# A change to a kernel

A Trainium2 kernel in raw Bass. Each change is traced through the code before it is run; then its result is given, and at the end why.

## The inputs

The reference program's inputs, by name, type and shape:

~~~text
x: float32 [12500, 64]
src: int32 [400000]
dst: int32 [400000]
edge_attr_16: float32 [400000, 16]
edge_type_16: int32 [400000]
L0_gnn_weight: float32 [16, 64, 64]
L1_gnn_W_l: float32 [64, 64]
L1_gnn_b_l: float32 [64]
L1_gnn_W_r: float32 [64, 64]
L1_gnn_W_e: float32 [16, 64]
L1_gnn_b_e: float32 [64]
~~~

## The kernel

This version passes the check below. Parts that the changes do not touch are left out, as marked.

~~~python
from contextlib import ExitStack
import concourse.bass as bass
from concourse import mybir
ALU = mybir.AluOpType
ACT = mybir.ActivationFunctionType
AX = mybir.AxisListType.X
F32 = mybir.dt.float32
I32 = mybir.dt.int32
U32 = mybir.dt.uint32
BF16 = mybir.dt.bfloat16
P = 128
G = 5
NG = 5
K = G * NG
WIN = 128
TB = 7
EPS = 1e-5
WD = 2
GRAIN = 16
WU = 2
WINS = 16
def gnn_two_layers(nc, x, src, dst, edge_attr, edge_type, w_rel, w_l, b_l, w_r, w_e, b_e, out):
    N, D = x.shape
    E = src.shape[0]
    R = w_rel.shape[0]
    A = edge_attr.shape[1]
    S = E // (P * K)
    NT = -(-N // P)
    NN = NT * P
    FULL = N // P
    PART = N - FULL * P
    WB = P // WD
    UB = WB // WU
    NP = NT // 2
    HW = NT * WD
    RUNS = E // GRAIN
    NODE_BITS = (N - 1).bit_length()
# ... lines 38 to 44 stand in the diff
    NB = NT // TB
    CNT = D
    M0 = D + 1 + A
    HALF = R * D // 2
    assert S * P * K == E and NB * TB == NT and NB % 2 == 0 and HALF == 512
    assert FULL == NT - 1 and S <= P and WIN == P and NT % 2 == 0 and WD == 2 and 2 * NODE_BITS < 32
    FP, FR = 125, RUNS // 125
    HC = 5
    assert FP * FR == RUNS and FR % (2 * HC) == 0
    HOLD = TB * P
    ROOM = HOLD + 3 * P
    DRIFT = P
    PER = N // S
    assert PER * S == N
    ready = [min(S, -(-(HOLD * (n + 1) + DRIFT) // PER)) for n in range(NB)]
    batch_of = [min(n for n in range(NB) if s < ready[n]) for s in range(S)]
    shift_at = [ready[n] * NG + 1 for n in range(NB)]
    def unit_slot(b, u):
        return ((b + 2) * UB + u) * SLOTS // UNITS
    units_at = [[(b, u) for b in range(-2, NT) for u in range(UB) if unit_slot(b, u) == c] for c in range(SLOTS)]
    full_at = [unit_slot(b, UB - 1) for b in range(NT)]
    turn_at = [unit_slot(2 * m - 1, UB - 1) - 1 for m in range(NP)]
    runs_at = [NG] + [unit_slot(2 * m - 2, RUNS_AT) for m in range(1, NP)]
    taken = set(turn_at) | {c + 1 for c in turn_at}
    mid_at = []
    for n in range(NB):
        def free_from(c, more):
            while any(c + i in taken for i in range(more + 1)):
                c += 1
            return c
        at = {"x1a": free_from(shift_at[n] + 1, 1)}
        at["x1b"] = free_from(at["x1a"] + 2, 1)
        at["sq"] = at["x1b"] + 2
        at["std"] = at["sq"] + 1
        at["norm"] = at["std"] + 1
        at["h"] = at["norm"] + 1
        at["hTa"] = free_from(at["h"] + 1, 1)
        at["hTb"] = free_from(at["hTa"] + 2, 1)
        at["pend"] = at["hTb"] + 2
        at["basea"] = free_from(at["hTb"] + 2, 2)
        at["baseb"] = free_from(at["basea"] + 3, 2)
        at["split"] = at["baseb"] + 3
        at["done"] = at["split"] + 2
        mid_at.append(at)
    bank_uses = sorted([(turn_at[m], "turn", m) for m in range(NP)]
                       + [(mid_at[n][k], k, n) for n in range(NB) for k in ("x1a", "x1b", "hTa", "hTb", "basea", "baseb")])
    bank_use = {(k, i): order for order, (c, k, i) in enumerate(bank_uses)}
    LAST = mid_at[NB - 1]["done"]
    early = [sum(mid_at[n]["done"] <= full_at[b] + 1 for n in range(NB)) for b in range(NT)]
    first_early = min(b for b in range(NT) if early[b])
    assert all(early[b] for b in range(first_early, NT)) and max(early) < NB
# ... lines 96 to 101 stand in the diff
    early_mult = {}
    for c in range(LAST):
# ... lines 104 to 110 stand in the diff
                    mults.append({"b": b, "t0": 0, "at": 0, "t1": early[b] * TB, "early": True})
                    early_mult[b] = len(mults) - 1
                else:
                    known = sum(mid_at[n]["done"] <= c for n in range(NB)) * TB
                    least = 3 * TB if c < SLOTS - 65 else 2 * TB if c < SLOTS - 20 else TB
                    can = [b for b in range(HEAD_WHOLE, NT) if c >= full_at[b] + STORE_SLOTS + LOAD_SLOTS
                           and c > mid_at[b // TB]["split"] and (b < first_early or b in early_mult)
                           and known - done[b] >= least]
                    if not can or not ROOM_SB * NG + LOAD_SLOTS <= c < SLOTS - AHEAD - 2:
                        break
                    b = max(can, key=lambda b: (min(known - done[b], MOST_TILES), -b))
                    mults.append({"b": b, "t0": done[b], "at": done[b], "t1": min(known, done[b] + MOST_TILES),
                                  "early": False})
            m = mults[-1]
            n = min(left, m["t1"] - m["at"])
            mults_at[c].append((len(mults) - 1, m["at"], m["at"] + n))
            left -= n
            m["at"] += n
            if m["at"] == m["t1"]:
# ... lines 130 to 136 stand in the diff
    late_load_at = [[] for c in range(SLOTS)]
    for c in range(LAST):
        for k, t0, t1 in mults_at[c]:
            for t in range(t0, t1):
                if (k, t) in late_piece:
                    late_load_at[c - LOAD_SLOTS].append(late_piece[k, t])
    PIECE = NT // 2
    LATE = (NB - 1) * TB
    cuts = [[c for c in (done[b], PIECE, LATE if b < HEAD else NT) if c >= done[b]] for b in range(NT)]
    pieces = [(b, t0, t1) for b in range(HEAD) for t0, t1 in zip(cuts[b], cuts[b][1:]) if t0 < t1]
    N_HEAD = len(pieces)
# ... lines 148 to 154 stand in the diff
    runs = nc.dram_tensor("edge_runs", (RUNS, P), I32, kind="Internal").ap()
    counts = [nc.dram_tensor(f"counts{h}", (NT // 2 * P, NT * P), BF16, kind="Internal").ap() for h in range(2)]
    with ExitStack() as ctx:
        def sb(name, shape, dt=F32):
            return ctx.enter_context(nc.sbuf_tensor(name, shape, dt))
        def sem(name):
            return ctx.enter_context(nc.semaphore(name))
        SUMC = NN + WIN
        arena = sb("arena", [P, 2 * SUMC + 3 * NT * D // 2])
        sum0, sum1, work = arena[:, 0:SUMC], arena[:, SUMC:2 * SUMC], arena[:, 2 * SUMC:]
        x_sb = sb("x_sb", [P, NT, D])
        idx, rel, last = (work[:, i * S * K:(i + 1) * S * K].rearrange("p (s k) -> p s k", k=K) for i in range(3))
        idx = idx.bitcast(I32)
        packed = rel.bitcast(I32)
        y3 = work[:, :].bitcast(BF16).rearrange("p (t c) -> p t c", t=NT)
        msg = sb("msg", [P, K, M0])
        onehot = sb("onehot", [P, K, WIN])
        attr = sb("attr", [P, K, A])
        istage = sb("istage", [P, K], I32)
        iota_i = sb("iota_i", [P, WIN], I32)
        iota_c = sb("iota_c", [P, 1], I32)
        iota = sb("iota", [P, WIN])
        iota_w = sb("iota_w", [P, WIN])
        icol = sb("icol", [P, 1])
        ident = sb("ident", [P, P])
        upper = sb("upper", [P, P])
        nxt = sb("nxt", [P, S], I32)
        mnp = attr[:, :, :].rearrange("p k a -> p (k a)")[:, 0:S]
        mxp = attr[:, :, :].rearrange("p k a -> p (k a)")[:, S:2 * S]
        first_b = sb("first_b", [P, S])
        col = sb("col", [P, 8])
        coli = sb("coli", [P, 4], I32)
        steps = sb("steps", [1, S, 4], I32)
        wrel = sb("wrel", [P, R, D])
        wcomb = sb("wcomb", [P, 2, D])
        bl = sb("bl", [P, D])
        eps = sb("eps", [P, 1])
        ones = sb("ones", [P, P])
        stat = sb("stat", [P, 2, 3, TB])
        WIN_F = (P + HW) // 2
        MID = 3 * TB * D
        IN_BATCH = 11
        batch = sb("batch", [P, MID + IN_BATCH * WIN_F])
        cen, sqr, hb = (batch[:, i * 2 * TB * D:(i + 1) * 2 * TB * D].rearrange("p (b t d) -> p b t d", b=2, t=TB)
                        for i in range(3))
        mcen, msqr, mhb = (batch[:, i * TB * D:(i + 1) * TB * D].rearrange("p (t d) -> p t d", t=TB) for i in range(3))
        red = batch[:, 0:4 * D].rearrange("p (b d) -> p b d", b=4)
        inv_cnt = sb("inv_cnt", [P, NT])
        bidx = sb("bidx", [P, NP + 1], I32)
        bstage = sb("bstage", [P, 1], I32)
        wbase = sb("wbase", [P, 1])
        iota_h = sb("iota_h", [P, HW], BF16)
        hist = sb("hist", [P, NP])
        tot = sb("tot", [NP, P])
        bad = sb("bad", [P, 4])
        flag = sb("flag", [1, 1], I32)
        dst_i = sum0[:, 0:S * K].bitcast(I32).rearrange("p (s k) -> p s k", k=K)
        typ_i = sum0[:, S * K:2 * S * K].bitcast(I32).rearrange("p (s k) -> p s k", k=K)
        tbuf = sum1[:, 0:TB * R * D].rearrange("p (b h c) -> p b h c", b=TB, h=2)
        o = TB * R * D
        dst_f = sum1[0:FP, o:o + E // FP].bitcast(I32).rearrange("p (c g) -> p c g", g=GRAIN)
        o += E // FP
        fcol_i = sum1[0:FP, o:o + 2 * FR].bitcast(I32).rearrange("p (q c) -> p q c", q=2)
        fcol = sum1[0:FP, o + 2 * FR:o + 3 * FR].bitcast(BF16).rearrange("p (q c) -> p q c", q=2)
        msg_flat = msg[:, :, :].rearrange("p k m -> p (k m)")
        oh_flat = onehot[:, :, :].rearrange("p k w -> p (k w)")
        cols1 = oh_flat[:, 0:2 * TB * P].rearrange("p (b t n) -> p b t n", b=2, t=TB)
        hTs = cols1
        o = TB * R * D
        o += 4 * R * D // 2
        twice = sum1[:, o:o + 2 * TB * P].rearrange("p (b t q d) -> p b t q d", b=2, t=TB, q=2)
# ... lines 226 to 242 left out
        pend = arena[:, o:o + NT * 3 * D // 2].rearrange("p (t c) -> p t c", t=NT)[:, :, 0:D]
        o += NT * 3 * D // 2
        IN_ARENA = WINS - IN_BATCH
        assert o + IN_ARENA * WIN_F <= 2 * SUMC
# ... lines 247 to 252 left out
        places = [work[:, i * PIECE * P // 2:(i + 1) * PIECE * P // 2].bitcast(BF16) for i in range(WORK_PLACES)]
        places += [cblk_f[:, h, i * PIECE * P:(i + 1) * PIECE * P] for h in range(2) for i in range(2)]
        ps = ctx.enter_context(nc.psum_tensor("ps", [P, 8, 512], F32))
# ... lines 256 to 304 left out
        FB = family("mid", NORM + ["cols", "sumT", "x1", "cnt", "inv", "h", "hT", "back", "sign", "bias", "base",
                                   "y", "yhi", "xbase", "res1", "ymid", "ylow", "bank", "evicted", "mean", "pend"])
# ... lines 307 to 309 left out
        FE = family("mult", ["done", "parts", "piece", "res"])
# ... lines 311 to 314 left out
        cloaded = [sem(f"cloaded{q}") for q in range(PLACES)]
# ... lines 316 to 318 left out
        got = [[sem(f"got{n}_{g}") for g in range(NG)] for n in range(2)]
        block = ctx.enter_context(nc.Block())
        xv, outv = (v[0:FULL * P, :].rearrange("(t p) d -> p t d", p=P) for v in (x, out))
        t0v = table0.rearrange("(t p r) d -> p t (r d)", p=P, r=R)
        t1v = table1.rearrange("(t p) d -> p t d", p=P)
        attrv = edge_attr.rearrange("(s p k) a -> s p (k a)", p=P, k=K)
        MOST = S * -(-N // WIN)
        def edges(v):
            return v.rearrange("(s p k) -> p s k", p=P, k=K)
        def n_from(n, least):
            return not isinstance(n, int) or n >= least
        def before_end(n, ahead):
            return not isinstance(n, int) or n + ahead < NB
        def is_dense(eng):
            return eng.value_load(flag[0:1, 0:1], min_val=0, max_val=1)
        def for_steps(eng, body, before=None, need_first=False):
            with eng.Fori(0, S) as s:
                t0 = eng.value_load(steps[0:1, bass.ds(s, 1), 0], min_val=0, max_val=MOST)
                t1 = eng.value_load(steps[0:1, bass.ds(s, 1), 1], min_val=1, max_val=MOST)
                first = None
                if need_first:
                    first = eng.value_load(steps[0:1, bass.ds(s, 1), 2], min_val=0, max_val=N - 1)
                if before:
                    before(s, t0)
                with eng.Fori(t0, t1) as t:
                    body(s, t, t0, first)
        def batches(eng, body):
            for n in range(2):
                body(n, n)
            with eng.Fori(1, NB // 2 - 1) as i:
                body(i * 2, 0)
                body(i * 2 + 1, 1)
            for n in range(NB - 2, NB):
                body(n, n % 2)
        def counts_of(b, t0, t1):
            return counts[b % 2][b // 2 * P:(b // 2 + 1) * P, t0 * P:t1 * P]
        def stores_of(b):
            return b // 2 * 16
        def added(s):
            return 1 + s + 2 * batch_of[s]
        def summed(n):
            return 1 + ready[n] + 2 * n
        def bank_free(eng, kind, i):
            if bank_use[kind, i] > 0:
                eng.wait_ge(FB["evicted"], bank_use[kind, i])
        def bank_full(eng, kind, i):
            eng.wait_ge(FB["bank"], bank_use[kind, i] + 1)
        def bank_evicted(eng, kind, i):
            eng.wait_ge(FB["evicted"], bank_use[kind, i] + 1)
        def has_pend(n):
            return (n + 1) * TB > first_early
        def pends(n):
            return sum(has_pend(i) for i in range(n + 1))
        def half_tiles(h):
            return (0, BANK_TILES) if h == "a" else (BANK_TILES, TB)
        def sum_cols(n, r0, r1, t0, t1):
            return sums2[n % 2][r0:r1, t0 * P:t1 * P]
        def bank_cols(r, t0, t1, c0, c1):
            return ps[0:r, 7, :].rearrange("p (t c) -> p t c", c=P)[:, 0:t1 - t0, c0:c1]
        def slots(v, s, g):
            return v[:, bass.ds(s, 1), g * G:g * G + G].rearrange("p s k -> p (s k)")
        def tiles(v, n):
            return v[:, bass.ds(n * TB, TB), :]
        def node_cols(v, r0, r1, n):
            return v[r0:r1, bass.ds(n * TB * P, TB * P)].rearrange("r (t p) -> r t p", p=P)
        def tile_cols(b, h, c):
            return ps[:, 4 * b + 2 * h:4 * b + 2 * h + 2, :].rearrange("p q c -> p (q c)")[:, 0:TB * P].rearrange(
                "p (t c) -> p t c", c=P)[:, :, 0:c]
        def spread(v):
            return v.unsqueeze(2).broadcast_to([P, TB, D])
        def unit_cols(b, u):
# ... lines 390 to 396 stand in the diff
                eng.wait_ge(FE["done"], k + 1)
            else:
                eng.wait_ge(FE["piece"], i + 1 - sum(j < k for j in late_mults))
        def tail_bank(b):
            return ps[:, TAIL_BANKS[b % len(TAIL_BANKS)], 0:3 * D]
        def gather_group(pool, ly, got, table, t, g):
            pool.wait_ge(ly["staged"], t * NG + (g + 1))
            pool.nop(nofuse=True)
            for k in range(g * G, g * G + G):
                pool.indirect_dma_start(
                    msg[:, k, 0:D], None, table,
                    bass.IndirectOffsetOnAxis(ap=istage[:, k:k + 1].bitcast(U32), axis=0)).then_inc(got[g], 16)
        def product_group(pe, ly, got, rows, t, g, bank=0, attr_by_act=False):
            pe.wait_ge(got[g], (t + 1) * (16 * G))
            pe.wait_ge(ly["oh"], t * NG + (g + 1))
            if attr_by_act:
                pe.wait_ge(ly["attr_used"], t * NG + (g + 2))
            for k in range(g * G, g * G + G):
                mm = pe.matmul(ps[0:rows, bank, 0:WIN], msg[:, k, 0:rows], onehot[:, k, :],
                               start=(k == 0), stop=(k == K - 1))
            mm.then_inc(ly["free"], 1)
        def stage_group(ly, s, t, g, eng, copy):
            eng.wait_ge(ly["free"], t * NG + (g + 1))
            copy(istage[:, g * G:g * G + G], slots(idx, s, g)).then_inc(ly["staged"], 1)
        def window_group(dve, ly, rows, s, t, g, attr_by_act=False):
            dve.wait_ge(ly["free"], t * NG + (g + 1))
            if rows > D and not attr_by_act:
                if g == 0:
                    dve.wait_ge(ly["attr"], (t + 1) * 16)
                nc.vector.tensor_tensor(
                    msg[:, g * G:g * G + G, D + 1:M0], attr[:, g * G:g * G + G, :],
                    slots(last, s, g).unsqueeze(2).broadcast_to([P, G, A]), ALU.mult).then_inc(ly["attr_used"], 1)
            for k in range(g * G, g * G + G):
                where = rel[:, bass.ds(s, 1), k:k + 1].rearrange("p s k -> p (s k)")
                ins = nc.vector.tensor_scalar(onehot[:, k, :], iota_w[:, :], where, None, ALU.is_equal)
            ins.then_inc(ly["oh"], 1)
        def add_window(dve, ly, sums, rows, t, at, bank=0):
            dve.wait_ge(ly["free"], t * NG + 2 * NG)
            dve.wait_ge(ly["acc"], t + 1)
            acc = sums[0:rows, bass.ds(at, WIN)]
            nc.vector.tensor_tensor(acc, acc, ps[0:rows, bank, 0:WIN], ALU.add).then_inc(ly["acc"], 1)
        def windows(dve, ly, sums, rows):
            def before(s, t0):
                dve.wait_ge(ly["win"], t0 + (s + 1))
                nc.vector.tensor_copy(iota_w[:, :], iota[:, :]).then_inc(ly["win"], 1)
            def step(s, t, t0, first):
                dve.wait_ge(ly["win"], t + (s + 2))
                for g in range(NG):
                    stage_group(ly, s, t, g, dve, nc.vector.tensor_copy)
                    window_group(dve, ly, rows, s, t, g)
                dve.wait_ge(ly["oh"], t * NG + NG)
                nc.vector.tensor_scalar(iota_w[:, :], iota_w[:, :], float(WIN), None, ALU.add).then_inc(ly["win"], 1)
                add_window(dve, ly, sums, rows, t, window_of(t, t0, first))
            for_steps(dve, step, before, need_first=True)
        FIND_STEPS, MARK_STEPS, BEFORE_STEPS = 9, 7, 2
        edge0 = col[:, 5:6]
        def find_count(s, t, each, k):
            return t * each + (s + 2) * BEFORE_STEPS + k
        def to_superblocks(dve, own, each, clear):
            nc.vector.memset(clear, 0.0).then_inc(own, 1)
            nc.vector.tensor_scalar(edge0, icol[:, :], float(K), float(-P * K), ALU.mult, ALU.add).then_inc(own, 1)
            def before(s, t0):
                dve.wait_ge(own, find_count(s, t0, each, -BEFORE_STEPS))
                nc.vector.tensor_copy(iota_w[:, :], iota[:, :]).then_inc(own, 1)
                nc.vector.tensor_scalar(edge0, edge0, float(P * K), None, ALU.add).then_inc(own, 1)
            return before
        def window_edges(dve, own, each, s, t):
            dve.wait_ge(own, find_count(s, t, each, 0))
            nc.vector.tensor_tensor(
                onehot[:, :, :], iota_w[:, :].unsqueeze(1).broadcast_to([P, K, WIN]),
                rel[:, bass.ds(s, 1), :].rearrange("p s k -> p (s k)").unsqueeze(2).broadcast_to([P, K, WIN]),
# ... lines 468 to 631 left out
        def _(sp):
# ... lines 633 to 664 left out
            def load_piece(i):
                b, t0, t1 = pieces[i]
                if i < WORK_PLACES:
# ... lines 668 to 671 left out
                elif i < PLACES:
                    h = (i - WORK_PLACES) // 2
                    sp.wait_ge(cstored[h], NT // 2 * 16)
                    sp.wait_ge(FE["done"], early_mult[NT - 2 + h] + 1)
                else:
                    sp.wait_ge(FT["piece"], i - PLACES + 1)
                sp.dma_start(places[i % PLACES][:, 0:(t1 - t0) * P],
                             counts_of(b, t0, t1)).then_inc(cloaded[i % PLACES], 16)
            def load_room(i):
                k, t0 = late_pieces[i]
                b, t1 = mults[k]["b"], min(t0 + ROOM_TILES, mults[k]["t1"])
# ... lines 683 to 691 left out
            with sp.If(dense > 0):
                for c in range(-NG, SLOTS):
                    if c % NG == 1 and c // NG + 1 < S:
                        load_attr(c // NG + 1, c // NG + 1)
                    if c in full_at:
                        store_counts(full_at.index(c))
# ... lines 698 to 700 left out
                    if c == SLOTS - AHEAD:
                        for i in range(WORK_PLACES):
                            load_piece(i)
                for i in range(WORK_PLACES, len(pieces)):
# ... lines 705 to 717 left out
        def _(act):
# ... lines 719 to 754 left out
            def write_unit(b, u):
                h = b % 2
                if u == 0 and b >= 2:
                    act.wait_ge(cstored[h], stores_of(b))
                    if b - 2 >= first_early:
                        act.wait_ge(FE["done"], early_mult[b - 2] + 1)
                act.wait_ge(FU["done"], b * UB + (u + 1))
                nc.scalar.copy(
                    cblk[:, h, :, u * WU * WD:(u + 1) * WU * WD].rearrange("p t (w d) -> p w t d", d=WD),
# ... lines 764 to 779 left out
            def take_y_half(n, half):
# ... lines 781 to 783 left out
                if has_pend(n):
                    act.wait_ge(FB["pend"], pends(n))
# ... lines 786 to 788 left out
            def mid_slot(c):
                for n in range(NB):
                    at = mid_at[n]
# ... lines 792 to 803 left out
            with act.If(dense > 0):
# ... lines 805 to 808 left out
                for c in range(LAST):
# ... lines 810 to 862 left out
        def _(pe):
            def hist_step(c, q, first=False, end=False):
                pe.wait_ge(s_hoh, c + 1)
                for k in range(HC):
                    mm = pe.matmul(ps[:, 7, 0:NP], hoh[:, q, k, 0:P], hoh[:, q, k, P:P + NP],
                                   start=(k == 0 and first), stop=(k == HC - 1 and end))
# ... lines 869 to 876 left out
            hist_step(HS - 1, 1, end=True)
# ... lines 878 to 897 left out
                for t in range(TB):
                    if n_from(n, 1) or t >= 2:
                        pe.wait_ge(FA["actout"], n * TB + (t - 1))
                        pe.wait_ge(FA["dveout"], n * TB + (t - 1))
                    for q in range(2):
                        bank, half = ps[:, 4 + 2 * ((h + t) % 2) + q, :], slice(q * HALF, (q + 1) * HALF)
                        mm = pe.matmul(bank, hTs[q * D:(q + 1) * D, h, t, :], wrel_flat[q * D:(q + 1) * D, half],
                                       start=True, stop=True)
                    mm.then_inc(FA["rows"], 1)
            def table_batch(n, h):
                pe.wait_ge(FA["norm"], n + 1)
                if n_from(n, 2):
                    pe.wait_ge(FA["relu"], n - 1)
                pe.nop(nofuse=True)
                for t in range(TB):
                    mm = pe.transpose(tile_cols(0, h, P)[:, t, :], twice[:, h, t].rearrange("p q d -> p (q d)"),
                                      ident[:, :])
                mm.then_inc(FA["hT"], 1)
                if n_from(n, 1):
                    rel_rows(n - 1, 1 - h)
            batches(pe, table_batch)
            rel_rows(NB - 1, 1)
            dense = is_dense(pe)
            def count_unit(b, u):
                pe.wait_ge(FU["onehots"], b * UB + (u + 1))
                if b * UB + u >= len(UNIT_BANKS):
                    pe.wait_ge(FU["out"], b * UB + u - len(UNIT_BANKS) + 1)
                for w in range(WU):
                    i = u % RING * WU + w
                    mm = pe.matmul(unit_cols(b, u)[:, w, :], oh_lo[i], oh_hi[i], start=True, stop=True)
                mm.then_inc(FU["done"], 1)
            def turn_keys(m):
                pe.wait_ge(FK["own"], (m + 1) * KEY_STEPS)
                bank_free(pe, "turn", m)
                pe.nop(nofuse=True)
                pe.transpose(ps[:, 7, 0:P], keys[:, 0, :], ident[:, :])
                pe.transpose(ps[:, 7, P:2 * P], keys[:, 1, :], ident[:, :]).then_inc(FB["bank"], 1)
            def mid_slot(c):
                for n in range(NB):
                    for half in "ab":
                        t0, t1 = half_tiles(half)
                        if c == mid_at[n]["x1" + half]:
                            pe.wait_ge(s_add, summed(n))
                            bank_free(pe, "x1" + half, n)
                            pe.nop(nofuse=True)
                            for t in range(t0, t1):
                                mm = pe.transpose(bank_cols(P, t0, t1, 0, M0)[:, t - t0, :],
                                                  sum_cols(n, 0, M0, t, t + 1), ident[0:M0, 0:M0])
                            mm.then_inc(FB["bank"], 1)
                        if c == mid_at[n]["hT" + half]:
                            pe.wait_ge(FB["h"], n + 1)
                            bank_free(pe, "hT" + half, n)
                            pe.nop(nofuse=True)
                            for t in range(t0, t1):
                                mm = pe.transpose(bank_cols(D, t0, t1, 0, P)[:, t - t0, :], msqr[:, t, :], ident[:, :])
                            mm.then_inc(FB["bank"], 1)
                        if c == mid_at[n]["base" + half]:
                            bank_free(pe, "base" + half, n)
                            bank_evicted(pe, "hT" + half, n)
                            pe.wait_ge(FB["sign"], 2 * n + ("ab".index(half) + 1))
                            pe.nop(nofuse=True)
                            for t in range(t0, t1):
                                mm = pe.matmul(bank_cols(P, t0, t1, 0, P)[:, t - t0, :], sum_cols(n, 0, M0, t, t + 1),
                                               wcomb[0:M0].rearrange("f q d -> f (q d)"), start=True, stop=True)
                            mm.then_inc(FB["bank"], 1)
            def mult_slot(c):
                for k, ta, tb in mults_at[c]:
                    m = mults[k]
                    b = m["b"]
                    if ta == m["t0"]:
# ... lines 968 to 975 stand in the diff
                        else:
                            q = (t - m["t0"]) % ROOM_TILES
                            i = late_piece[k, t - q]
                            if q == 0:
                                pe.wait_ge(roomed[i % ROOMS], (i // ROOMS + 1) * 16)
                            weights = rooms[i % ROOMS][:, q, :]
                        mm = pe.matmul(mult_bank(k), weights, y3d[:, t, :], start=(t == m["t0"]), stop=(t == m["t1"] - 1))
                        if t == m["t1"] - 1:
                            mm.then_inc(FE["done"], 1)
                        elif not m["early"] and q == ROOM_TILES - 1:
                            mm.then_inc(FE["piece"], 1)
            def tail_matmul(i, t):
                b, t0, t1 = pieces[i]
# ... lines 989 to 994 stand in the diff
                    pe.wait_ge(cloaded[i % PLACES], (i // PLACES + 1) * 16)
                    pe.wait_ge(FB["ylow"], -(-t1 // TB))
                mm = pe.matmul(tail_bank(b), places[i % PLACES].rearrange("p (t n) -> p t n", n=P)[:, t - t0, :],
                               y3d[:, t, :], start=(t == done[b]), stop=(t == NT - 1))
                if t == t1 - 1:
                    mm.then_inc(FT["piece"], 1)
            with pe.If(dense > 0):
                head = [(i, t) for i in range(N_HEAD) for t in range(*pieces[i][1:])]
                each = -(-len(head) // (LAST - SLOTS - 2))
                for c in range(LAST):
                    if c in turn_at:
                        turn_keys(turn_at.index(c))
                    mid_slot(c)
                    if c < SLOTS:
                        for b, u in units_at[c]:
                            if b >= 0:
                                count_unit(b, u)
                    mult_slot(c)
                    if c < SLOTS:
                        s = c // NG
                        if c % NG == 0 and s >= 2:
                            pe.wait_ge(s_add, added(s - 2) + 1)
                        product_group(pe, LY[0], got[0], M0, s, c % NG, s % 2, attr_by_act=True)
                    if c >= SLOTS + 2:
                        for i, t in head[(c - SLOTS - 2) * each:(c - SLOTS - 1) * each]:
                            tail_matmul(i, t)
                pe.wait_ge(FB["ylow"], NB)
                for i in range(N_HEAD, len(pieces)):
                    for t in range(*pieces[i][1:]):
                        tail_matmul(i, t)
            with pe.Else():
                find_last_products(pe)
                general_products(pe, LY[0], got[0], M0)
                def turn_h(n, h):
                    pe.wait_ge(FB["h"], n + 1)
                    if n_from(n, 2):
                        pe.wait_ge(FB["back"], n - 1)
                    pe.nop(nofuse=True)
                    for t in range(TB):
                        mm = pe.transpose(tile_cols(1, h, P)[0:D, t, :], sqr[:, h, t, :], ident[:, :])
                    mm.then_inc(FB["hT"], 1)
                    pe.wait_ge(FB["back"], n + 1)
                    pe.wait_ge(FB["sign"], n + 1)
                    for t in range(TB):
                        mm = pe.matmul(tile_cols(0, h, P)[:, t, :], cols0[0:M0, h, t, :],
                                       wcomb[0:M0].rearrange("f q d -> f (q d)"), start=True, stop=True)
                    mm.then_inc(FB["base"], 1)
                def mid_batch(n, h):
                    pe.wait_ge(FB["cols"], n + 1)
                    if n_from(n, 2):
                        pe.wait_ge(FB["xbase"], n - 1)
                        pe.wait_ge(FB["yhi"], n - 1)
                    for t in range(TB):
                        mm = pe.transpose(tile_cols(0, h, M0)[:, t, :], cols0[0:M0, h, t, :], ident[0:M0, 0:M0])
                    mm.then_inc(FB["sumT"], 1)
                    if n_from(n, 1):
                        turn_h(n - 1, 1 - h)
                batches(pe, mid_batch)
                turn_h(NB - 1, 1)
                general_products(pe, LY[1], got[1], D)
                def turn_sums(n, h):
                    pe.wait_ge(FC["cols1"], n + 1)
                    pe.nop(nofuse=True)
                    for t in range(TB):
                        mm = pe.transpose(tile_cols(1, h, P)[:, t, 0:D], cols1[0:D, h, t, :], ident[0:D, 0:D])
                    mm.then_inc(FC["turned"], 1)
                batches(pe, turn_sums)
        @block.vector
        def _(dve):
            chain = [0]
# ... lines 1065 to 1204 left out
            def unit_onehots(b, u):
                if b >= 1 or u >= RING:
                    dve.wait_ge(FU["done"], b * UB + u - RING + 1)
                for w in range(WU):
                    c, i = b % 2 * WB + u * WU + w, u % RING * WU + w
# ... lines 1210 to 1265 left out
            def add_pend(n):
# ... lines 1267 to 1271 left out
                dve.wait_ge(FE["parts"], early_mult[b1 - 1] + 1)
                nc.vector.tensor_tensor(part, pend[:, b0:b1, :], inv_cnt[:, b0:b1].unsqueeze(2).broadcast_to(
# ... lines 1274 to 1276 left out
                nc.vector.tensor_tensor(xt, xt, part, ALU.add).then_inc(FB["pend"], 1)
            def base_half(n, half):
# ... lines 1279 to 1282 left out
                if has_pend(n):
                    dve.wait_ge(FB["pend"], pends(n))
                xt = x_sb[:, n * TB + t0:n * TB + t1, :]
                nc.vector.tensor_tensor(xt, xt, bank_cols(P, t0, t1, 0, D), ALU.add).then_inc(FB["evicted"], 1)
            def split_first(n):
                part = y3d[:, n * TB:(n + 1) * TB, :]
                dve.wait_ge(FB["y"], 4 * n + 4)
                if has_pend(n):
                    dve.wait_ge(FB["pend"], pends(n))
# ... lines 1292 to 1301 left out
            def mid_slot(c):
                for n in range(NB):
                    at = mid_at[n]
                    if c == shift_at[n] and n < NB - 1:
                        shift_sums(n)
                    for half in "ab":
                        if c == at["x1" + half] + 1:
                            x1_half(n, half)
                    if c == at["x1b"] + 1:
                        center(n)
                    if c == at["sq"]:
                        variance(n)
                    if c == at["norm"]:
                        scale(n)
                    if c == at["pend"] and has_pend(n):
                        add_pend(n)
                    for half in "ab":
                        if c == at["base" + half] + 2:
                            base_half(n, half)
                    if c == at["split"]:
                        split_first(n)
                    if c == at["split"] + 1:
                        split_second(n)
            def mult_result(k):
                m = mults[k]
                b = m["b"]
                dve.wait_ge(FE["done"], k + 1)
                three = mult_bank(k).rearrange("p (q d) -> p d q", q=3)
                if m["early"]:
                    nc.vector.tensor_reduce(pend[:, b, :], three, AX, ALU.add).then_inc(FE["parts"], 1)
                    return
                i = late_mults.index(k)
                if i >= 2:
                    dve.wait_ge(FE["res"], i - 1)
                nc.vector.tensor_reduce(red2[:, i % 2], three, AX, ALU.add).then_inc(FE["parts"], 1)
                dve.wait_ge(FE["parts"], k + 1)
                bank_evicted(dve, "baseb", b // TB)
                xt = x_sb[:, b, :]
                nc.vector.scalar_tensor_tensor(out=xt, in0=red2[:, i % 2], scalar=inv_cnt[:, b:b + 1], in1=xt,
                                               op0=ALU.mult, op1=ALU.add).then_inc(FE["res"], 1)
            def tail_result(b):
                dve.wait_ge(FT["piece"], last_piece[b] + 1)
                if b >= 4:
                    dve.wait_ge(FC["res"], b - 3)
                nc.vector.tensor_reduce(red[:, b % 4], tail_bank(b).rearrange("p (q d) -> p d q", q=3), AX,
                                        ALU.add).then_inc(FC["mean"], 1)
                dve.wait_ge(FC["mean"], b + 1)
                xt = x_sb[:, b, :]
                nc.vector.scalar_tensor_tensor(out=xt, in0=red[:, b % 4], scalar=inv_cnt[:, b:b + 1], in1=xt,
                                               op0=ALU.mult, op1=ALU.add).then_inc(FC["res"], 1)
            dve.wait_ge(s_edges, 3)
            dve.wait_ge(s_rowno, 2)
            with dve.If(dense > 0):
                for b in range(TB):
                    dve.wait_ge(tstored[b], 16 * NB)
                stage_runs(0)
                nc.vector.memset(sums2[0][0:M0, :], 0.0).then_inc(s_add, 1)
                dve.wait_ge(s_ones, 1)
                for c in range(AHEAD):
                    window_group(dve, LY[0], M0, 0, 0, c, attr_by_act=True)
                for c in range(LAST):
                    if c % NG == 1 and NG < c <= SLOTS + 1:
                        add_superblock(c // NG - 1)
                    mid_slot(c)
                    s, g = (c + AHEAD) // NG, (c + AHEAD) % NG
                    if s < S:
                        window_group(dve, LY[0], M0, s, s, g, attr_by_act=True)
                    if c < SLOTS:
                        for b, u in units_at[c]:
                            if b >= 0:
                                unit_onehots(b, u)
                            if u % 2 == 0 and u // 2 < KEY_STEPS and b % 2 == 1 and b + 1 < NT:
                                make_keys((b + 1) // 2, u // 2)
# ... lines 1375 to 1381 stand in the diff
                dve.wait_ge(FE["res"], len(late_mults))
                for b in range(NT):
                    tail_result(b)
            with dve.Else():
                for b in range(TB):
                    dve.wait_ge(tstored[b], 16 * NB)
                dve.wait_ge(s_ones, 1)
                find_last(dve)
                mark_last(dve)
                nc.vector.memset(sum1[:, :], 0.0).then_inc(LY[1]["acc"], 1)
                windows(dve, LY[0], sum0, M0)
                n_steps = dve.value_load(steps[0:1, S - 1:S, 1], min_val=1, max_val=MOST)
                dve.wait_ge(LY[0]["acc"], n_steps + 1)
                dve.sem_inc(s_end, 1)
                def split_y(n, h, k):
                    part = y3[:, bass.ds(n * TB, TB), :]
                    if k == 0:
                        dve.wait_ge(FB["y"], n + 1)
                        dve.wait_ge(FB["yhi"], n + 1)
                        nc.vector.tensor_tensor(tiles(x_sb, n), tiles(x_sb, n), tile_cols(0, h, P)[:, :, 0:D],
                                                ALU.add).then_inc(FB["xbase"], 1)
                    if k == 1:
                        nc.vector.tensor_tensor(hb[:, h], cen[:, h], part[:, :, 0:D], ALU.subtract).then_inc(FB["res1"], 1)
                    if k == 2:
                        dve.wait_ge(FB["res1"], n + 1)
                        nc.vector.tensor_copy(part[:, :, D:2 * D], hb[:, h]).then_inc(FB["ymid"], 1)
                    if k == 3:
                        dve.wait_ge(FB["ymid"], n + 1)
                        nc.vector.tensor_tensor(part[:, :, 2 * D:3 * D], hb[:, h], part[:, :, D:2 * D],
                                                ALU.subtract).then_inc(FB["ylow"], 1)
                def mid_batch(n, h):
                    dve.wait_ge(FB["sumT"], n + 1)
                    sums = tile_cols(0, h, M0)
                    nc.vector.tensor_tensor(tiles(x_sb, n), tiles(x_sb, n), sums[:, :, 0:D], ALU.add).then_inc(FB["x1"], 1)
                    nc.vector.tensor_scalar(inv_cnt[:, bass.ds(n * TB, TB)], sums[:, :, CNT], 1.0, None,
                                            ALU.max).then_inc(FB["cnt"], 1)
                    dve.wait_ge(FB["x1"], n + 1)
                    if n_from(n, 2):
                        dve.wait_ge(FB["h"], n - 1)
                    for k in range(NSTEPS):
                        norm_step(dve, FB, n, h, k)
                        if n_from(n, 1) and k == 4:
                            split_y(n - 1, 1 - h, 0)
                            split_y(n - 1, 1 - h, 1)
                        if n_from(n, 1) and k == 5:
                            split_y(n - 1, 1 - h, 2)
                            split_y(n - 1, 1 - h, 3)
                        if k == 3:
                            nc.vector.tensor_tensor(tiles(x_sb, n), tiles(x_sb, n), bl[:, :].unsqueeze(1).broadcast_to(
                                [P, TB, D]), ALU.add).then_inc(FB["bias"], 1)
                batches(dve, mid_batch)
                for k in range(4):
                    split_y(NB - 1, 1, k)
                dve.wait_ge(FB["cnt"], NB)
                nc.vector.reciprocal(inv_cnt[:, :], inv_cnt[:, :]).then_inc(FB["inv"], 1)
                dve.wait_ge(FB["inv"], 1)
                dve.wait_ge(FB["xbase"], NB)
                dve.wait_ge(s_dst1, 16)
                nc.vector.tensor_tensor(rel, dst_i, first_b[:, :].unsqueeze(2).broadcast_to([P, S, K]),
                                        ALU.subtract).then_inc(s_rel1, 1)
                dve.wait_ge(s_rel1, 1)
                dve.wait_ge(s_src1, 16)
                dve.sem_inc(LY[1]["free"], NG)
                dve.sem_inc(LY[1]["win"], 1)
                windows(dve, LY[1], sum1, D)
                n_steps = dve.value_load(steps[0:1, S - 1:S, 1], min_val=1, max_val=MOST)
                dve.wait_ge(LY[1]["acc"], n_steps + 1)
                def results(n, h):
                    dve.wait_ge(FC["turned"], n + 1)
                    nc.vector.tensor_tensor(sqr[:, h], tile_cols(1, h, D), spread(inv_cnt[:, bass.ds(n * TB, TB)]),
                                            ALU.mult).then_inc(FC["mean"], 1)
# ... lines 1453 to 1476 left out
~~~

## The check

Each version is built for the chip and then run in the instruction-level simulator with its race detector on. The run must end, and the outputs must be finite and agree with the reference within bounds. A version can fail by a data race, a semaphore race, a deadlock, NaN or inf, wrong values, a read of memory that it has not written, or a refusal by the build. The simulator fills memory that was never written with NaN and refuses most reads of bytes that still belong to an earlier tile. The race detector takes semaphore waits and drains, with what follows from them, as order. Queue order serves between TensorE's matmuls and transposes, except in the row-tile case below; on another engine it does not order a compute instruction's write after an earlier compute instruction's read, whatever the distance. It also counts as data races, when nothing orders them, two engines on one PSUM bank and 32-partition quadrant, reads included; two matmuls from different row tiles of one tiling mode into one bank and quadrant; and two Pool instructions in which different Q7 cores both read or both write the same 16 partitions, the cores being counted from each operand's start partition. A wait on an engine's compute instruction covers its earlier compute instructions. Most reads of SBUF or PSUM bytes last written under another tensor's name are refused, padding included.

## Change 1, to the kernel above

~~~diff
--- before.py
+++ after.py
@@ -38,7 +38,7 @@
     MAXRUN = RUNS - P // GRAIN
     AHEAD = 3
     RUNS_AT, KEY_STEPS = 16, 9
-    RING, UNIT_BANKS = WINS // WU, (2, 3, 4)
+    RING, UNIT_BANKS = WINS // WU, (2, 3)
     SLOTS = S * NG
     UNITS = (NT + 2) * UB
     BANK_TILES = 4
@@ -96,6 +96,7 @@
     EACH, MOST_TILES, ROOM_TILES, STORE_SLOTS, LOAD_SLOTS = 26, 28, TB, 4, 3
     ROOMS, ROOM_SB = 6, -(-ROOM_TILES * P // K)
     HEAD, HEAD_WHOLE = 5, 3
+    SUM_BANKS, TAKEN = (4, 5, 6), 2
     done = [0] * NT
     mults = []
     mults_at = [[] for c in range(LAST)]
@@ -104,7 +105,7 @@
         left = EACH
         while left:
             if not mults or mults[-1]["at"] == mults[-1]["t1"]:
-                if len(mults) >= 2 and mults[-2]["end"] + 2 > c:
+                if len(mults) >= len(SUM_BANKS) and mults[-len(SUM_BANKS)]["end"] + TAKEN > c:
                     break
                 b = first_early + len(early_mult)
                 if b < NT and c > full_at[b]:
@@ -130,7 +131,8 @@
                 m["end"] = c
                 done[m["b"]] = m["t1"]
     for b, k in early_mult.items():
-        assert full_at[b] < mults[k]["end"] <= full_at[b] + 6 and mults[k]["end"] + 1 < mid_at[b // TB]["pend"]
+        assert full_at[b] < mults[k]["end"] <= full_at[b] + 6 and mults[k]["end"] + TAKEN - 1 < mid_at[b // TB]["pend"]
+    assert all(m["end"] + TAKEN - 1 < LAST for m in mults)
     late_mults = [k for k, m in enumerate(mults) if not m["early"]]
     late_pieces = [(k, t) for k in late_mults for t in range(mults[k]["t0"], mults[k]["t1"], ROOM_TILES)]
     late_piece = {piece: i for i, piece in enumerate(late_pieces)}
@@ -148,7 +150,7 @@
     pieces += [(b, LATE, NT) for b in range(HEAD)]
     pieces += [(b, t0, t1) for b in range(HEAD, NT) for t0, t1 in zip(cuts[b], cuts[b][1:]) if t0 < t1]
     last_piece = [max(i for i, piece in enumerate(pieces) if piece[0] == b) for b in range(NT)]
-    PLACES, WORK_PLACES, TAIL_BANKS = 7, 3, (2, 3, 4, 0, 1)
+    PLACES, WORK_PLACES, TAIL_BANKS = 7, 3, (2, 3, 0, 1, 4)
     table0 = nc.dram_tensor("rel_table", (NN * R, D), F32, kind="Internal").ap()
     table1 = nc.dram_tensor("y_table", (NN, D), F32, kind="Internal").ap()
     ends = nc.dram_tensor("edge_ends", (E,), I32, kind="Internal").ap()
@@ -390,7 +392,7 @@
             q = UNIT_BANKS[(b * UB + u) % len(UNIT_BANKS)]
             return ps[:, q, :].rearrange("p (w c) -> p w c", w=WU)[:, :, 0:HW]
         def mult_bank(k):
-            return ps[:, 5 + k % 2, 0:3 * D]
+            return ps[:, SUM_BANKS[k % len(SUM_BANKS)], 0:3 * D]
         def room_read(eng, i):
             k, t = late_pieces[i]
             if t + ROOM_TILES >= mults[k]["t1"]:
@@ -968,8 +970,8 @@
                         pe.wait_ge(FB["ylow"], m["t1"] // TB)
                         if m["early"]:
                             pe.wait_ge(FU["out"], (b + 1) * UB)
-                        if k >= 2:
-                            pe.wait_ge(FE["parts"], k - 1)
+                        if k >= len(SUM_BANKS):
+                            pe.wait_ge(FE["parts"], k - len(SUM_BANKS) + 1)
                     for t in range(ta, tb):
                         if m["early"]:
                             weights = cblk[:, b % 2, t, :]
@@ -989,6 +991,7 @@
                 if t == done[b]:
                     pe.wait_ge(FU["out"], NT * UB)
                     pe.wait_ge(s_add, added(S - 1) + 1)
+                    pe.wait_ge(FE["parts"], len(mults))
                     if b >= len(TAIL_BANKS):
                         pe.wait_ge(FC["mean"], b - len(TAIL_BANKS) + 1)
                 if t == t0:
@@ -1375,7 +1378,7 @@
                             if u == UB - 1 and b % 2 == 1 and b + 1 < NT:
                                 take_keys((b + 1) // 2)
                     for k, m in enumerate(mults):
-                        if c == m["end"] + 1:
+                        if c == m["end"] + TAKEN - 1:
                             mult_result(k)
                 bank_evicted(dve, "baseb", NB - 1)
                 dve.wait_ge(FB["ylow"], NB)
~~~

### Trace

1. The hunks in order:
   - `UNIT_BANKS` goes from (2, 3, 4) to (2, 3): PSUM banks of the count units, waits on `FU["out"]`.
   - `SUM_BANKS, TAKEN = (4, 5, 6), 2` is added.
   - The planner's bank limit becomes three mults back instead of two.
   - The assertion on early mults is reworded, and one on every `end` is added.
   - `TAIL_BANKS` becomes (2, 3, 0, 1, 4).
   - `mult_bank` uses bank 4, 5 or 6 by `k % 3`.
   - The PE's reuse wait becomes `FE["parts"] >= k - 2` from k = 3.
   - `tail_matmul` gains `pe.wait_ge(FE["parts"], len(mults))` at `t == done[b]`.
   - DVE calls `mult_result` at `m["end"] + TAKEN - 1`.

2. Sizes come first. `twice` packs q = 2 copies of d into 128 columns, so D = 64, and HALF = 512 gives R = 16. P * K = 3200 and GRAIN = 16 give RUNS = 200S. RUNS = 125 * FR with FR divisible by 10 makes S a multiple of 25. `work` holds three arrays of S * K floats. `twice` ends at 7168 + 2048 + 1792 = 11008 columns of sum1, which has NT * 128 + 128 columns. NT is a multiple of 14, and 84 gives only 10880, so NT >= 98. `unit_cols` puts HW = 2NT into 256 columns, so NT <= 128; 112 would need N of 14209 to 14336. Take NT = 98, NB = 14, with N near 12500. Then UB = 32, UNITS = 3200, SLOTS = 5S.

3. Unit banks. `count_unit` waits `FU["out"] >= j - 1` for unit j (j = `b * UB + u`), and bank j % 2 was last used by unit j - 2, the (j - 1)th out. Unit 2 waits for 1, unit 3199 - 64 = 3135 waits for 3134. The count matches.
   Could two banks deadlock where three did not? `write_unit(b, 0)` on ACT waits for early mult b - 2. With S = 125, `unit_slot(b, 0)` is (b + 2) * 6.25 and `full_at[b - 2]` is b * 6.25 + 6.05, both floored, so 6 or 7 slots lie between. An early mult of at most 91 tiles at 26 a slot, behind at most 27 leftover tiles, ends by full + 5. The units of b come later, so that wait is met first. The rest of ACT's slot order is left out. For S = 125 a slot has 5 or 6 units, more than either bank count, so ACT already had to evict inside the slot. No failure shows here.

4. Mult banks. `mult_bank(0)` is bank 4. Who read bank 4 before? `rel_rows` wrote banks 4 to 7, read by ACT and DVE. DVE waits `tstored[b] >= 16 * NB` for all seven before its dense loop, so the table rows were evicted and stored. The PE then waits on `FB["ylow"]`, a later DVE chain. Units no longer touch bank 4, and product groups use `s % 2`, banks 0 and 1. Closed.

5. Reuse inside mults. Mult 3 waits `parts >= 1` (mult 0 reduced), mult 4 waits for 2, mult k for k - 2. `mult_result` adds exactly one `parts` per mult in both branches, and in the late branch DVE itself waits `parts >= k + 1`. The planner starts mult k only when mult k - 3 has `end + 2 <= c`, and DVE reduces that one in slot end + 1 <= c - 1, before it needs anything of the PE's slot c. This wait neither races nor deadlocks.

6. Result slot. `TAKEN - 1` is 1, so `c == m["end"] + 1` as before. The early assertion keeps its number. For an `m["end"]` up to SLOTS + 4, LAST exceeds it: `ready[13]` = S, `shift_at[13]` = SLOTS + 1, and `done` is over 20 slots later. Closed.

7. Tail banks. b = 0..4 map to 2, 3, 0, 1, 4. Banks 2 and 3 are covered by `FU["out"] >= NT * UB`, banks 0 and 1 by `s_add`, bank 4 by the new wait on `parts`. Reuse waits `FC["mean"] >= b - 4`, so b = 5 needs result 0. The data order is right.

8. Can the new wait be met where it stands? It runs inside the PE's slot loop. `if c >= SLOTS + 2` calls `tail_matmul` on `head[0:each]` when c = SLOTS + 2. The order in one PE slot is `count_unit`, `mult_slot(c)`, then the tail. The first head item is piece 0: b = 0, and late mults start at b = `HEAD_WHOLE` = 3, so done[0] = 0 and t = 0 equals `done[b]`. The wait therefore executes at c = SLOTS + 2 and requires every mult to be reduced.

9. When does the last mult end? Early mult for b = 97: `full_at[97]` = (99 * 32 + 31) * SLOTS // 3200 = SLOTS - 1. The planner requires `c > full_at[b]`, so it starts at slot SLOTS at the earliest. Its length is `early[97] * TB`, counting batches with `done <= SLOTS`.
   - S = 125, N = 12500: PER = 100, ready[12] = ceil(11776 / 100) = 118, shift 591, done about 612 plus any slots pushed by `taken`, below 625. So early[97] = 13, or 91 tiles.
   - S = 100: ready[12] = 95, shift 476, done about 497 or a few more. Even if it misses 500, batch 11 counts: 12 * 7 = 84 tiles.
   - S = 50: ready[11] = 44, shift 221, done about 242 before pushes; 84 tiles if it stays within 250.

10. Step 9 wrote slot 625 as `full_at + 1` only implicitly; it is set out here for S = 125. SLOTS = 625, `full_at[97]` = 624. With EACH = 26 the mult takes tiles 0..25 in slot 625, 26..51 in 626, 52..77 in 627, 78..90 in 628. The tail begins in slot 627 after `mult_slot(627)`. Tiles 78..90 are issued only in `mult_slot(628)`, and only tile 90, at `t == m["t1"] - 1`, increments `FE["done"]`. With 84 tiles, 78..83 also fall in slot SLOTS + 3. A start delayed by another mult only moves this later.

11. The cycle: PE in slot 627 waits `FE["parts"] >= len(mults)`. DVE's last `parts` increment follows `dve.wait_ge(FE["done"], k + 1)` for that mult. `FE["done"]` comes from the PE in slot 628, behind the wait on the same queue. `parts` stays at `len(mults) - 1`. No other printed line increments `parts`, and the old wait `k - 1` agrees with one per mult. Before the change the first tail matmul waited only for `FU["out"]` and `s_add`, both obtainable by then.

12. Remaining place: denser late mults on six rooms. A slot touches at most five seven-tile pieces, and loads lead by 3 slots, so SP's wait for piece i - 6 reaches at most the PE's slot c of the piece. Attr loads run almost a superblock ahead. SP's exact lines are left out; nothing printed fails.

13. Weighing: banks and reuse counts close. The fault met first, on every schedule of the dense path, is the tail's wait for all mults at slot SLOTS + 2, while the mult of b = 97 still has tiles in slot SLOTS + 3. The semaphore protects bank 4 correctly but stands before its own producer. Slight doubt remains over the inferred S. The forecast is a deadlock.

Verdict before the run: it deadlocks (chance of passing: 6 in 100).

### Result

The version deadlocked.

~~~text
DeadlockException: Deadlock detected!
simulate(): machine quiescent with 15 timeline(s) still parked — deadlock:
  Core 0: PE waits for DVE, DVE waits for PE.
  The program has branches, so an instruction said to be still to come may never run.
  Core 0: PE is stuck at I-52152 (EventSemaphore, just before kernel.py:1000): mult_pa
~~~

## Trying a fix

Steps 8 to 11 found it: the message, cut at "mult_pa", places PE before kernel.py:1000, the first tail matmul, behind the added wait on FE["parts"], while DVE waits for PE's last early mult. Only tail bank 4 needs that wait, first at b = 4.

~~~diff
--- before.py
+++ after.py
@@ -992,5 +992,6 @@
                     pe.wait_ge(FU["out"], NT * UB)
                     pe.wait_ge(s_add, added(S - 1) + 1)
-                    pe.wait_ge(FE["parts"], len(mults))
+                    if TAIL_BANKS[b % len(TAIL_BANKS)] in SUM_BANKS:
+                        pe.wait_ge(FE["parts"], len(mults))
                     if b >= len(TAIL_BANKS):
                         pe.wait_ge(FC["mean"], b - len(TAIL_BANKS) + 1)
~~~

Tail banks 2, 3, 0 and 1 never held mult sums, so they keep their own waits. At least 273 head tiles precede b = 4; at most 23 run per slot, which puts its start beyond SLOTS + 12, while the last mult ends by SLOTS + 5. Bank 4 therefore stays guarded without a cycle. The remaining risk is a hidden fault in the denser late mults, their room loads or the two unit banks. Chance of passing: 87 in 100.

The patched version passed the check.

The pass confirms that the wait on `FE["parts"]` stood too early, and that it can be met at b = 4, where bank 4 is first reused; no chip run was made. The patch cures the fault and gives up no printed part of the change. The 273, the 23 and SLOTS + 12 in the forecast rest on the inferred NT = 98. The message says only that DVE waits for PE; that it waits for the last early mult is inferred from the code in steps 9 to 11. No other printed place needs the same mend, and no run tested another hunk alone.

## Why change 1 failed

An in-order queue cannot wait for work that stands behind it. The rule follows from the code: the PE issues both the tail and the mults. Before the change the tail used banks 2, 3, 4, 0 and 1 and the mults banks 5 and 6, so the tail's banks needed no wait for the mults. A chip would hang too; the Trainium skill's page on debugging hangs lists unsatisfiable semaphore waits as a cause.

The trace in hindsight. The trace's verdict was right, and steps 8 to 11 decided it. Step 2 is false in "N of 14209 to 14336": `FULL == NT - 1` excludes 14336. It also passes over NT = 126, a multiple of 14 that its bound of 128 allows. Neither touches the argument that the wait stands before its own producer. Step 11 is false in saying that the first tail matmul waited only for `FU["out"]` and `s_add` before the change: at `t == t0` it also waited for `cloaded` and `FB["ylow"]`. The patched version keeps both waits, so they do not make the cycle. NT = 98 and S = 125 in steps 2, 3, 9 and 10 are inferred, not printed. Step 3 rests on a partly omitted ACT order, and step 12 on omitted SP lines. The patched version keeps two unit banks and three sum banks, so the simulator pass settles those doubts for the check, not for a chip.

To carry over. When a wait for all results of a planned series is put into an interleaved slot loop, compare the first slot where it executes with the last slot in which the same engine still issues work those results need. If the wait executes before that work is issued, move it to the first reuse of the guarded bank, and check that this reuse stands behind that work in the queue.
